# A change to a kernel

A Trainium2 kernel in raw Bass. Each change is traced through the code before it is run; then its result is given, and at the end why.

## The inputs

The reference program's inputs, by name, type and shape:

~~~text
x: float32 [100000, 64]
src: int32 [25000]
dst: int32 [25000]
edge_attr_32: float32 [25000, 32]
L0_gnn_W1: float32 [64, 128]
L0_gnn_b1: float32 [128]
L0_gnn_W2: float32 [128, 64]
L0_gnn_b2: float32 [64]
L1_gnn_W1: float32 [5, 64, 128]
L1_gnn_b1: float32 [5, 128]
L1_gnn_W2: float32 [5, 128, 64]
L1_gnn_b2: float32 [5, 64]
L1_gnn_We1: float32 [5, 32, 64]
L1_gnn_be1: float32 [5, 64]
L1_gnn_We2: float32 [5, 64, 64]
L1_gnn_be2: float32 [5, 64]
L1_gnn_res_w: float32 [5]
L1_gnn_dot_scale: float32 [5]
L1_gnn_ln_g: float32 [5, 64]
L1_gnn_ln_b: float32 [5, 64]
~~~

## The kernel

This version passes the check below. Parts that the changes do not touch are left out, as marked.

~~~python
import concourse.bass as bass
from concourse import mybir
from contextlib import ExitStack, contextmanager
fp32 = mybir.dt.float32
i32 = mybir.dt.int32
ALU = mybir.AluOpType
ACT = mybir.ActivationFunctionType
AX = mybir.AxisListType
N = 100000
E = 25000
F = 64
HID = 128
EF = 32
# ... lines 14 to 17 left out
P = 128
ET = 8
BE = ET * P
BODIES = -(-E // BE)
EP = BODIES * BE
GRP = BE // 2
LIVE = -(-(E - (BODIES - 1) * BE) // P)
TILES = EP // P
HT = TILES // 2
PADV = 131071
FAR = 1 << 20
ROWS = BODIES * P * 2 * ET
NB = 8
# ... lines 31 to 37 left out
CREDIT = 4
class Body:
# ... lines 40 to 46 left out
    def at(self, back, skip=0):
        return self.value(("at", back, skip), (self.layer - skip) * self.count + self.i + 1 + CREDIT - back)
    now = property(lambda self: self.at(0))
    prev = property(lambda self: self.at(1))
    older = property(lambda self: self.at(2))
# ... lines 52 to 56 left out
    def in2(self, m=1, more=0, skip=0):
        uses = (self.layer - skip) * ((self.count + 1 - self.u) // 2) + self.j * 2 + self.c // 2 + 1
        return self.value(("in2", m, more, skip), uses * (16 * m) + 16 * more)
    def in4(self, m=1, more=0, skip=0):
        uses = (self.layer - skip) * ((self.count + 3 - self.w) // 4) + self.j + self.c // 4 + 1
        return self.value(("in4", m, more, skip), uses * (16 * m) + 16 * more)
def staged(eng, count, *stages, layer=0):
    top = max(ahead for ahead, _ in stages)
    def beside(c, j, lo, hi):
        bodies = {}
        for ahead, step in stages:
            if lo <= c + ahead < hi:
                if ahead not in bodies:
                    bodies[ahead] = Body(eng, c + ahead, j, count, layer)
                step(bodies[ahead])
    turns = (count - top) // 4
    for c in range(-top, 0):
        beside(c, 0, 0, count)
    with eng.Fori(0, turns) as j:
        for c in range(4):
            beside(c, j, 0, count)
    for c in range(count - 4 * turns):
        beside(c, turns, 0, count - 4 * turns)
def wait_apart(eng, passed, *waits):
    for semaphore, value in waits:
        eng.wait_ge(semaphore, value)
    eng.sem_inc(passed, 1)
# ... lines 84 to 90 left out
def norm_moments(nc, dve, t, s, b, G, np_=P):
# ... lines 92 to 100 left out
def norm_rstd(nc, act, t, s, b, G, epsc, np_=P):
# ... lines 102 to 111 left out
def gnn_kernel(nc, x, src, dst, ea, l0w1, l0b1, l0w2, l0b2, w1, b1, w2, b2, we1, be1, we2, be2,
# ... lines 113 to 115 left out
    agg_d = dram("agg_d", (N + P, F), fp32)
    x1_d = dram("x1_d", (N, F), fp32)
    map_d = dram("map_d", (N, 1), i32)
    src_d = dram("src_d", (EP + 2,), i32)
    dst_d = dram("dst_d", (EP + 2,), i32)
    ea_d = dram("ea_d", (EP, EF), fp32)
    eat_d = dram("eat_d", (BODIES, 2 * EF, GRP), fp32)
    flag_d = dram("flag_d", (EP,), fp32)
    st_d = dram("st_d", (2 * BODIES * P, 2 * ET * F), fp32)
# ... lines 125 to 127 left out
    with ctx:
        def sb(name, shape, dt=fp32):
            return ctx.enter_context(nc.sbuf_tensor(name, shape, dt))
        def pool_sem(name):
            return ctx.enter_context(nc.semaphore(name))
# ... lines 133 to 151 left out
        dsti = sb("dsti", [P, TILES], i32)
        srci = sb("srci", [P, TILES], i32)
        lasti = sb("lasti", [P, TILES], i32)
        srcf = sb("srcf", [P, TILES])
        rowi = sb("rowi", [P, TILES], i32)
        pidx = sb("pidx", [P, 2, TILES], i32)
        flags = sb("flags", [P, BODIES * GRP])
        PS = [ctx.enter_context(nc.psum_tensor(f"bank{i}", [P, 512], fp32)) for i in range(6)]
        PS2 = ctx.enter_context(nc.psum_tensor("banks67", [P, 1024], fp32))
# ... lines 161 to 165 left out
def semaphores(nc, prefix, clear=True):
    mine = []
    with ExitStack() as held:
        def sem(name):
            mine.append(held.enter_context(nc.semaphore(prefix + name)))
            return mine[-1]
        yield sem
        if clear:
            with nc.Block() as block:
                @block.sync
                def _(sp):
                    for k in mine:
# ... lines 178 to 188 stand in the diff
            return ctx.enter_context(nc.sbuf_tensor(name, shape, dt))
        mapfill = sb("mapfill", [CP, N // CP], i32)
        padi = sb("padi", [1, EP - E + 1], i32)
        prec = sb("prec", [1, 1], i32)
        cur = sb("cur", [HT, 2, P], i32)
        prv = sb("prv", [HT, 2, P], i32)
        gt = sb("gt", [HT, 2 * P])
        gtm = sb("gtm", [HT, 1])
        unsorted_i = sb("unsorted_i", [1, 1], i32)
        allkeys = sb("allkeys", [P, EP], i32)
        edgef = sb("edgef", [P, TILES])
# ... lines 200 to 206 left out
        s_ranki = sb("s_ranki", [P, 1], i32)
        s_listi = sb("s_listi", [P, 1], i32)
        s_srci = sb("s_srci", [P, 1], i32)
        s_dsti = sb("s_dsti", [P, 1], i32)
        s_ea = sb("s_ea", [P, EF])
        filled = sem("filled")
        weights_in = sem("weights_in")
        zeroed = sem("zeroed")
        padded = sem("padded")
        copied = sem("copied")
# ... lines 217 to 227 left out
        passed = sem("pool_passed")
        ranked = sem("ranked")
        keys_in, tile_in, moved = (v["pool_sem"](k) for k in ("keys_in", "tile_in", "moved"))
        block = ctx.enter_context(nc.Block())
        @block.sync
        def _(sp):
            sp.dma_start(dst_d[1:E + 1].rearrange("(a b) -> a b", a=8), dst.rearrange("(a b) -> a b", a=8)).then_inc(copied, 16)
            sp.dma_start(src_d[1:E + 1].rearrange("(a b) -> a b", a=8), src.rearrange("(a b) -> a b", a=8)).then_inc(copied, 16)
            sp.dma_start(ea_d[0:E, :].rearrange("(a b) f -> a (b f)", a=100), ea.rearrange("(a b) f -> a (b f)", a=100)).then_inc(copied, 16)
            sp.wait_ge(filled, 1)
            sp.dma_start(dst_d[E + 1:EP + 2].rearrange("(a b) -> a b", a=1), v_pad := padi[0:1, :]).then_inc(padded, 16)
            sp.dma_start(src_d[E + 1:EP + 2].rearrange("(a b) -> a b", a=1), v_pad).then_inc(padded, 16)
            sp.dma_start(dst_d[0:1].rearrange("(a b) -> a b", a=1), prec[:]).then_inc(padded, 16)
            sp.dma_start(src_d[0:1].rearrange("(a b) -> a b", a=1), prec[:]).then_inc(padded, 16)
            sp.wait_ge(filled, 2)
            sp.dma_start(ea_d[E:EP, :].rearrange("(a b) f -> a (b f)", a=100), flags[0:100, 0:(EP - E) // 100 * EF]).then_inc(zeroed, 16)
            sp.wait_ge(copied, 48)
            sp.wait_ge(padded, 64)
# ... lines 246 to 259 stand in the diff
                     (v["b10"][:], v["l0b1"].rearrange("(p o) -> p o", o=1)),
                     (rd[:, 0, :], v["res_w"].rearrange("(o l) -> o l", o=1).to_broadcast([P, L])),
                     (rd[:, 1, :], v["dot_scale"].rearrange("(o l) -> o l", o=1).to_broadcast([P, L]))]
            for h in (0, 1):
# ... lines 264 to 285 left out
        def _(pool):
# ... lines 287 to 300 left out
            with pool.If(unsorted > 0):
                pool.dma_start(allkeys[:], dst_d[1:EP + 1].rearrange("(o e) -> o e", o=1).to_broadcast([P, EP])).then_inc(keys_in, 16)
# ... lines 303 to 306 left out
                def move(lo, n, np_):
# ... lines 308 to 311 left out
                    pool.dma_start(s_ea[0:np_, :], ea[bass.ds(lo, np_), :]).then_inc(tile_in, 16)
                    wait_apart(pool, passed, (tile_in, n * 48), (ranked, n))
                    for to, at, of in ((dst_d.rearrange("(e o) -> e o", o=1), s_listi, s_dsti),
                                       (src_d.rearrange("(e o) -> e o", o=1), s_listi, s_srci), (ea_d, s_ranki, s_ea)):
                        pool.indirect_dma_start(out=to, out_offset=bass.IndirectOffsetOnAxis(ap=at[0:np_, 0:1], axis=0),
                                                in_=of[0:np_, :], in_offset=None).then_inc(moved, 16)
# ... lines 318 to 323 left out
        def _(dve):
# ... lines 325 to 333 left out
            nc.vector.memset(prec[:], -1).then_inc(filled, 1)
            nc.vector.memset(mapfill[:], FAR)
            nc.vector.memset(flags[:], 0.0).then_inc(filled, 1)
# ... lines 337 to 342 left out
            nc.vector.tensor_copy(unsorted_i[:], PS[0][0:1, 0:1]).then_inc(flag_set, 1)
# ... lines 344 to 358 left out
            with dve.If(unsorted > 0):
                dve.wait_ge(keys_in, 16)
                dve.wait_ge(iotas, 1)
                def rank(t, n, np_):
# ... lines 363 to 367 left out
                    with dve.Fori(0, EP // CH) as c:
# ... lines 369 to 375 left out
                        nc.vector.tensor_tensor(s_lt[0:np_, :], s_lt[0:np_, :], s_eq[0:np_, :], ALU.add)
                        nc.vector.tensor_scalar(s_edge[:], s_edge[:], float(CH), None, ALU.subtract)
                        dve.drain()
                        nc.vector.tensor_reduce(s_sum[0:np_, :], s_lt[0:np_, :], AX.X, ALU.add)
                        dve.drain()
                        nc.vector.tensor_tensor(s_rank[0:np_, :], s_rank[0:np_, :], s_sum[0:np_, :], ALU.add)
                        dve.drain()
                    nc.vector.tensor_copy(s_ranki[:], s_rank[:])
                    nc.vector.tensor_scalar(s_listi[:], s_rank[:], 1.0, None, ALU.add).then_inc(ranked, 1)
# ... lines 385 to 389 left out
        def _(pe):
            pe.wait_ge(over, 1)
            pe.wait_ge(base_made, 2)
            nc.tensor.matmul(PS[0][0:1, 0:1], gtm[:, 0:1], v["onesc"][0:HT, 0:1], start=True, stop=True).then_inc(total, 1)
            pe.wait_ge(cen_set, 1)
# ... lines 395 to 404 stand in the diff
        raw = {k: sb(f"raw_{k}", [HT, 2, P], i32) for k in ("src", "cur", "prv", "nxt")}
        rowf = {k: sb(f"rowf_{k}", [HT, 2, P]) for k in ("src", "dst", "last", "eq", "flag")}
        srcbc = sb("srcbc", [P, 2, BE], i32)
        ean = sb("ean", [P, 2, ET, EF])
        eat = sb("eat", [2 * EF, 2, GRP])
        G = sb("fs_G", [P, 2, ET, F])
        H = sb("fs_H", [P, ET, F])
# ... lines 412 to 414 left out
        sc = sb("fs_sc", [P, ET])
        cnt = sb("fs_cnt", [P, ET])
        okm = sb("fs_okm", [P, ET])
        first = sb("fs_first", [P, ET])
# ... lines 419 to 439 stand in the diff
                                 "ea_turned", "eat_set", "copied", "added")
        s = {k: sem(k) for k in body_sems}
        passed, pe_passed = sem("pool_passed"), sem("pe_passed")
        block = ctx.enter_context(nc.Block())
        ea_v = ea_d.rearrange("(b a k p) f -> b a k p f", a=2, k=ET // 2, p=P)
        @block.sync
        def _(sp):
            for k in body_sems:
                sp.sem_inc(s[k], CREDIT)
            for h in (0, 1):
                lo, hi = h * EP // 2, (h + 1) * EP // 2
                for k, of, o in (("src", src_d, 1), ("cur", dst_d, 1), ("prv", dst_d, 0), ("nxt", dst_d, 2)):
                    sp.dma_start(raw[k][:, h, :], of[lo + o:hi + o].rearrange("(q j) -> q j", j=P)).then_inc(raw_in, 16)
            sp.dma_start(eat_d[0], flags[0:2 * EF, 0:GRP]).then_inc(eat_out[0], 16)
# ... lines 454 to 459 stand in the diff
            fv = flag_d.rearrange("(o b a c) -> o a b c", o=1, a=2, c=GRP)
            for a in (0, 1):
                sp.dma_start(flags[a * F:(a + 1) * F, :].rearrange("p (b c) -> p b c", c=GRP),
                             fv[:, a, :, :].to_broadcast([F, BODIES, GRP])).then_inc(flags_in, 16)
            def load(b):
                sp.wait_ge(s["eqs"], b.older)
                sp.dma_start(srcbc[:, b.u, :], src_d[bass.ds(b.i * BE + 1, BE)].rearrange("(o e) -> o e", o=1).to_broadcast([P, BE])).then_inc(src_in[b.u], 16)
                sp.wait_ge(s["ea_turned"], b.older)
                for a in (0, 1):
# ... lines 469 to 511 stand in the diff
            nc.scalar.preload_act_table_set(ACT_SET)
            def front(b):
                act.wait_ge(s["ea_turned"], b.now)
                act.wait_ge(eat_out[b.u], b.in2())
                nc.scalar.copy(eat[:, b.u, :], PS[3][0:2 * EF, 0:GRP]).then_inc(s["eat_set"], 1)
                norm_rstd(nc, act, t, s, b, ET, epsc)
                act.wait_ge(s["eat_set"], b.now)
                act.dma_start(eat_d[bass.ds(b.i, 1)].rearrange("o f c -> (o f) c"), eat[:, b.u, :]).then_inc(eat_out[b.u], 16)
            def back(b):
                act.wait_ge(s["selected"], b.now)
                act.wait_ge(s["added"], b.older)
                nc.scalar.copy(sums[:, b.u].rearrange("p k f -> p (k f)"), PS[4][:]).then_inc(s["summed"], 1)
            staged(act, BODIES, (0, back), (1, front))
            act.wait_ge(eat_out[0], 16 * ((BODIES + 1) // 2 + 1))
            act.wait_ge(eat_out[1], 16 * (BODIES // 2 + 1))
        @block.vector
        def _(dve):
            chain = [0]
            def link(ins):
# ... lines 531 to 537 stand in the diff
            nc.vector.tensor_copy(rowf["dst"][:], raw["cur"][:])
            nc.vector.tensor_tensor(rowf["flag"][:], raw["cur"][:], raw["prv"][:], ALU.is_equal)
            link(nc.vector.tensor_tensor(rowf["eq"][:], raw["cur"][:], raw["nxt"][:], ALU.is_equal))
            link(nc.vector.scalar_tensor_tensor(rowf["last"][:], rowf["eq"][:], float(FAR), rowf["dst"][:], ALU.mult, ALU.add))
            nc.vector.memset(junk[:], 0.0).then_inc(dchain, 1)
            chain[0] += 1
            dve.wait_ge(turned, 1)
            for to, n in ((srci, 0), (srcf, 0), (dsti, 1), (lasti, 2)):
                nb = BODIES
                last = nc.vector.tensor_copy(to[:].rearrange("p (b k a) -> p b a k", b=nb, a=2),
                                             PS[n][:, 0:TILES].rearrange("p (b a k) -> p b a k", b=nb, a=2))
            last.then_inc(lists, 1)
            dve.wait_ge(lists, 1)
            def front(b):
                nc.vector.tensor_copy(sc[:], srcf[:, bass.ds(b.i * ET, ET)]).then_inc(s["sc_set"], 1)
                dve.wait_ge(s["sc_set"], b.now)
                dve.wait_ge(src_in[b.u], b.in2())
                dve.wait_ge(s["selected"], b.prev)
                for k in range(ET):
                    at = (k % 2) * GRP + (k // 2) * P
                    last = nc.vector.tensor_scalar(eq[:, k, :], srcbc[:, b.u, at:at + P], sc[:, k:k + 1], None, ALU.is_equal)
                last.then_inc(s["eqs"], 1)
                dve.wait_ge(s["eqs"], b.now)
                for k in range(ET):
                    last = nc.vector.tensor_tensor_reduce(out=junk[:, k, :], in0=eq[:, k, :], in1=tril[:], scale=1.0, scalar=0.0,
                                                          op0=ALU.mult, op1=ALU.add, accum_out=cnt[:, k:k + 1])
                last.then_inc(s["cnts"], 1)
                nc.vector.tensor_scalar(okm[:], sc[:], float(N), None, ALU.is_lt).then_inc(s["oks"], 1)
                dve.wait_ge(s["cnts"], b.now)
                dve.wait_ge(s["oks"], b.now)
                nc.vector.scalar_tensor_tensor(first[:], cnt[:], 0.5, okm[:], ALU.is_lt, ALU.mult).then_inc(s["firsts"], 1)
                dve.wait_ge(s["firsts"], b.now)
                nc.vector.scalar_tensor_tensor(rel[:], sc[:], spare[:, 0:1], first[:], ALU.subtract, ALU.mult).then_inc(s["rels"], 1)
                dve.wait_ge(s["rels"], b.now)
                dve.wait_ge(s["added"], b.older)
                nc.vector.tensor_scalar(addi[:, b.u, :], rel[:], spare[:, 0:1], None, ALU.add).then_inc(s["addrs"], 1)
                dve.wait_ge(gathered[b.u], b.in2(8))
                norm_stats(nc, dve, t, s, b, G[:, b.u], 0, ET).then_inc(s["stats"], 1)
                norm_moments(nc, dve, t, s, b, ET)
                nc.vector.scalar_tensor_tensor(t["ctr"][:], over(t["tw"][:], F), -0.5, G[:, b.u], ALU.mult, ALU.add).then_inc(s["centred"], 1)
                dve.wait_ge(s["centred"], b.now)
                dve.wait_ge(s["rstd"], b.now)
                nc.vector.scalar_tensor_tensor(H[:], t["ctr"][:], 0.0, over(t["rs"][:], F), ALU.max, ALU.mult).then_inc(s["act_in"], 1)
            staged(dve, BODIES, (1, front))
        @block.tensor
        def _(pe):
            pe.wait_ge(dchain, 2)
            for n, k in enumerate(("src", "dst", "last")):
                for h in (0, 1):
                    last = nc.tensor.transpose(PS[n][:, h * HT:(h + 1) * HT], rowf[k][:, h, :], ident[0:HT, 0:HT])
            last.then_inc(turned, 1)
            def front(b):
                wait_apart(pe, pe_passed, (ea_in[b.u], b.in2(2)), (s["eat_set"], b.prev))
                for k in range(ET // 2):
                    last = nc.tensor.transpose(PS[3][0:2 * EF, k * P:(k + 1) * P],
                                               ean[:, b.u, 2 * k:2 * k + 2, :].rearrange("p a f -> p (a f)"), ident[:])
                last.then_inc(s["ea_turned"], 1)
            def back(b):
                pe.wait_ge(s["act_in"], b.now)
                pe.wait_ge(s["summed"], b.prev)
                for k in range(ET):
                    last = nc.tensor.matmul(PS[4][:, k * F:(k + 1) * F], eq[:, k, :], H[:, k, :], start=True, stop=True)
                last.then_inc(s["selected"], 1)
            staged(pe, BODIES, (0, back), (1, front))
# ... lines 602 to 608 stand in the diff
        def sb(name, shape, dt=fp32):
            return ctx.enter_context(nc.sbuf_tensor(name, shape, dt))
        X = sb("fm_X", [P, 4, NB, F])
        A = sb("fm_A", [P, 4, NB, F])
        H = sb("fm_H", [P, NB, F])
        HA = sb("fm_HA", [P, NB, F])
        HT_ = sb("fm_HT", [P, NB // 2 * P])
# ... lines 616 to 630 stand in the diff
        def rows(b):
            if isinstance(b.i, int) and b.i == FULL:
                return slice(FULL * BN, N), TAIL
            return bass.ds(b.i * BN, BN), P
        def nparts(b):
# ... lines 636 to 643 stand in the diff
                sp.dma_start(X[0:n, b.w], x[r, :].rearrange("(p g) f -> p g f", g=NB)).then_inc(x_in[b.w], 16)
                sp.dma_start(A[0:n, b.w], agg_d[r, :].rearrange("(p g) f -> p g f", g=NB)).then_inc(x_in[b.w], 16)
            def store(b):
                r, n = rows(b)
                sp.wait_ge(s["sum_set"], b.now)
                sp.dma_start(x1_d[r, :].rearrange("(p g) f -> p g f", g=NB), Y[0:n, b.u]).then_inc(y_out[b.u], 16)
            sp.wait_ge(yclear, 1)
            for u in (0, 1):
                sp.dma_start(x1_d[u * BN:(u + 1) * BN, :].rearrange("(p g) f -> p g f", g=NB), Y[:, u]).then_inc(y_out[u], 16)
                sp.wait_ge(y_out[u], 16)
            staged(sp, BLK, (3, load), (0, store))
            sp.wait_ge(y_out[0], 16 * (BLK // 2 + 1))
# ... lines 656 to 662 stand in the diff
                dve.wait_ge(x_in[b.w], b.in4(2))
                norm_stats(nc, dve, t, s, b, X[:, b.w], 0, NB, n).then_inc(s["stats"], 1)
                norm_moments(nc, dve, t, s, b, NB, n)
# ... lines 666 to 708 stand in the diff
            def rstd(b):
                norm_rstd(nc, act, t, s, b, NB, epsc, nparts(b))
            def turned(b):
                n = nparts(b)
                act.wait_ge(s["turned"], b.now)
                act.wait_ge(s["hidden"], b.prev)
                nc.scalar.copy(HT_[:, 0:4 * n], PS[0][:, 0:4 * n]).then_inc(s["turned_set"], 1)
            def back(b):
                n = nparts(b)
                act.wait_ge(s["hidden"], b.now)
                act.wait_ge(s["mlp"], b.prev)
                nc.scalar.activation(R[:, :, 0:4 * n], PS2[:].rearrange("p (a c) -> p a c", a=2)[:, :, 0:4 * n], ACT.Relu,
                                     bias=b10[:, 0:1]).then_inc(s["hidden_set"], 1)
            def out_turned(b):
                n = nparts(b)
                act.wait_ge(s["mlp"], b.now)
                act.wait_ge(s["natural"], b.prev)
                nc.scalar.activation(OT[:, 0:4 * n], PS[2][:, 0:4 * n], ACT.Identity, bias=b20[:, 0:1]).then_inc(s["out_set"], 1)
            staged(act, BLK, (0, back), (1, turned), (2, rstd), (0, out_turned))
        @block.tensor
        def _(pe):
            def turn(b):
                n = nparts(b)
                pe.wait_ge(s["with_sums"], b.now)
                pe.wait_ge(s["turned_set"], b.prev)
# ... lines 734 to 736 left out
                last.then_inc(s["turned"], 1)
            def up(b):
                n = nparts(b)
                pe.wait_ge(s["turned_set"], b.now)
                pe.wait_ge(s["hidden_set"], b.prev)
# ... lines 742 to 745 left out
            def back(b):
                n = nparts(b)
                pe.wait_ge(s["hidden_set"], b.now)
                pe.wait_ge(s["out_set"], b.prev)
# ... lines 750 to 752 left out
            def turn_back(b):
                n = nparts(b)
                pe.wait_ge(s["out_set"], b.now)
                pe.wait_ge(s["sum_set"], b.prev)
# ... lines 757 to 760 left out
def layers(nc, v):
    x1_d, map_d, st_d, st_rows, xd_d, eat_d, out = (v[k] for k in ("x1_d", "map_d", "st_d", "st_rows", "xd_d", "eat_d", "out"))
    ident, cen, avg, ceng, cenb, epsc, gcol, bcol = (v[k] for k in ("ident", "cen", "avg", "ceng", "cenb", "epsc", "gcol", "bcol"))
    wall, wcur, flags, srci, dsti, lasti, pidx = (v[k] for k in ("wall", "wcur", "flags", "srci", "dsti", "lasti", "pidx"))
    PS, PS2 = v["PS"], v["PS2"]
    NORMS = L + 1
    S2 = 2 * ET
    with semaphores(nc, "ly_", clear=False) as sem, ExitStack() as ctx:
        def sb(name, shape, dt=fp32):
            return ctx.enter_context(nc.sbuf_tensor("ly_" + name, shape, dt))
# ... lines 771 to 783 left out
        gi = sb("gi", [P, 4, S2], i32)
# ... lines 785 to 795 left out
        x1_in = [v["pool_sem"](f"x1_in{w}") for w in range(4)]
        xd_out = [sem(f"xd_out{w}") for w in range(4)]
        st_in = [sem(f"st_in{w}") for w in range(4)]
        looked = [v["pool_sem"](f"looked{w}") for w in range(4)]
# ... lines 800 to 802 left out
        scattered = [v["pool_sem"](f"scattered{u}") for u in (0, 1)]
        xn_in = [sem(f"xn_in{w}") for w in range(4)]
        on_out = [sem("on_out0"), sem("on_out1")]
        edge_sems = ("idx", "turned", "xt", "e_up", "e1", "e1_leaky", "hidden", "hb", "hb_leaky", "e_down", "e2", "mlp", "msg", "scan_a",
                     "shift_a", "carb", "scan_b", "shift_b", "car", "back", "sum", "scaled", "gained", "done")
# ... lines 808 to 823 left out
        passed, pe_passed = sem("pool_passed"), sem("pe_passed")
# ... lines 825 to 840 left out
        def _(sp):
# ... lines 842 to 849 left out
            for u in (0, 1):
                sp.dma_start(st_d[u * P:(u + 1) * P, :], NS[:, u].rearrange("p g f -> p (g f)")).then_inc(st_out[u], 16)
# ... lines 852 to 854 left out
            def load_ea(b):
                sp.wait_ge(s["e_up"], b.oldest)
                sp.dma_start(EAT[:, b.w, :], eat_d[bass.ds(b.i, 1)].rearrange("o f c -> (o f) c")).then_inc(ea_in[b.w], 16)
            def load_state(b):
                sp.wait_ge(s["centred"], b.oldest)
                sp.dma_start(ST[:, b.w].rearrange("p g f -> p (g f)"), st_d[before_rows(b), :]).then_inc(st_in[b.w], 16)
# ... lines 861 to 863 left out
            def load_targets(b):
                sp.wait_ge(sl["gone"], b.at(2, L - 1))
                sp.dma_start(XD[:, b.u].rearrange("p g f -> p (g f)"), xd_d[bass.ds(b.i * P, P), :]).then_inc(xd_in[b.u], 16)
            def store_targets(b):
                sp.wait_ge(x1_in[b.w], b.in4(S2))
                sp.dma_start(xd_d[bass.ds(b.i * P, P), :], X1[:, b.w, ET:, :].rearrange("p g f -> p (g f)")).then_inc(xd_out[b.w], 16)
            def store_state(b):
                sp.wait_ge(s["done"], b.now)
                sp.dma_start(st_d[state_rows(b), :], NS[:, b.u].rearrange("p g f -> p (g f)")).then_inc(st_out[b.u], 16)
# ... lines 873 to 875 left out
            def begin(l):
                for u in (0, 1):
                    sp.wait_ge(st_out[u], l * (16 * ((BODIES + 1 - u) // 2)) + 16)
                if isinstance(l, int):
                    for w in range(4):
                        sp.wait_ge(xd_out[w], 16 * ((BODIES + 3 - w) // 4) + 16)
# ... lines 882 to 886 left out
        def _(pool):
            pool.wait_ge(cleared, 1)
            def first_idx(b):
                pool.wait_ge(s0["centred"], b.oldest)
                nc.gpsimd.tensor_copy(gi[:, b.w, 0:ET], srci[:, bass.ds(b.i * ET, ET)])
                nc.gpsimd.tensor_copy(gi[:, b.w, ET:], dsti[:, bass.ds(b.i * ET, ET)]).then_inc(s["idx"], 1)
            def gather_x1(b):
                wait_apart(pool, passed, (s["idx"], b.now), (xd_out[b.w], b.in4()))
                for k in range(S2):
                    pool.indirect_dma_start(out=X1[:, b.w, k, :], out_offset=None, in_=x1_d,
                                            in_offset=bass.IndirectOffsetOnAxis(ap=gi[:, b.w, k:k + 1], axis=0),
                                            bounds_check=N - 1, oob_is_err=False).then_inc(x1_in[b.w], 16)
            def idx(b):
                pool.wait_ge(s["turned"], b.oldest)
                nc.gpsimd.tensor_copy(gi[:, b.w, 0:ET], pidx[:, bass.ds((b.layer + 1) % 2, 1), bass.ds(b.i * ET, ET)].rearrange("p o k -> p (o k)")).then_inc(s["idx"], 1)
            def look(b):
                wait_apart(pool, passed, (s["idx"], b.now), (st_in[b.w], b.in4(skip=1)))
                for k in range(ET):
                    pool.indirect_dma_start(out=ST[:, b.w, k, :], out_offset=None, in_=st_rows,
                                            in_offset=bass.IndirectOffsetOnAxis(ap=gi[:, b.w, k:k + 1], axis=0),
                                            bounds_check=2 * ROWS - 1, oob_is_err=False).then_inc(looked[b.w], 16)
            def last_idx(b):
                nc.gpsimd.tensor_copy(li[:, b.u, :], lasti[:, bass.ds(b.i * ET, ET)]).then_inc(sl["idx"], 1)
            def scatter(b):
                wait_apart(pool, passed, (sl["idx"], b.at(0, L - 1)), (sl["final"], b.at(0, L - 1)))
                for k in range(ET):
# ... lines 913 to 918 stand in the diff
                pool.wait_ge(weights, l + 1)
                if isinstance(l, int):
# ... lines 921 to 927 stand in the diff
                def step(b):
                    pe.wait_ge(*ready(b))
                    pe.wait_ge(s["e2"], b.now)
                    for k in range(ET // 2):
                        last = nc.tensor.transpose(EDGE_IN[:, k * P:(k + 1) * P],
                                                   ST[:, b.w, 2 * k:2 * k + 2, :].rearrange("p a f -> p (a f)"), ident[:])
                    last.then_inc(s["turned"], 1)
                return step
            turn_first = turn(lambda b: (s0["ready"], b.now))
            turn_next = turn(lambda b: (looked[b.w], b.in4(ET, skip=1)))
            def e_up(b):
                pe.wait_ge(ea_in[b.w], b.in4())
                pe.wait_ge(s["xt"], b.prev)
                nc.tensor.matmul(EDGE_IN[:], wcur[0:2 * EF, E1_C:E1_C + HID], EAT[:, b.w, :], start=True, stop=True).then_inc(s["e_up"], 1)
            def up(b):
                pe.wait_ge(s["xt"], b.now)
                pe.wait_ge(s["hb"], b.prev)
                for a in (0, 1):
                    last = nc.tensor.matmul(PS2[:, a * GRP:(a + 1) * GRP], wcur[a * F:(a + 1) * F, W1_C:W1_C + HID],
# ... lines 947 to 951 left out
            def down(b):
                pe.wait_ge(s["hb_leaky"], b.now)
                pe.wait_ge(s["sum"], b.prev)
# ... lines 955 to 963 left out
            def turn_back(b):
# ... lines 965 to 967 left out
                last.then_inc(s["back"], 1)
# ... lines 969 to 975 left out
            def n_c(q):
                def step(b):
                    if q:
                        pe.wait_ge(sn[("normed", q - 1)], b.now)
                        pe.wait_ge(*bank_free(q, b, "normed"))
                    else:
                        pe.wait_ge(sn["first"], b.now)
                    nc.tensor.matmul(CENTRED[PAIR[q]][:, 0:CC], cen[:] if q < 2 else ceng[:, q - 2, :], Y[:, q, :],
                                     start=True, stop=True).then_inc(sn[("centred", q)], 1)
                return step
            def n_v(q):
                def step(b):
                    pe.wait_ge(sn[("squared", q)], b.now)
                    pe.wait_ge(*bank_free(q, b, "log"))
                    if q == CHAIN_STEPS[0][0]:
                        pe.wait_ge(sn["sum"], b.of(AHEAD[NORMS - 1] - AHEAD[q] - 1))
                    nc.tensor.matmul(VAR[PAIR[q]][:, 0:CC], avg[:], SQ[:, PAIR[q], :], start=True, stop=True).then_inc(sn[("var", q)], 1)
# ... lines 993 to 1009 left out
        def _(act):
# ... lines 1011 to 1036 left out
            def n_q(q):
                def step(b):
                    act.wait_ge(sn[("centred", q)], b.now)
                    shift = 0.0 if q < 2 else cenb[:, q - 2:q - 1]
                    nc.scalar.activation(SQ[:, PAIR[q], :], CENTRED[PAIR[q]][:, 0:CC], ACT.Square, bias=shift).then_inc(sn[("squared", q)], 1)
                return step
            def n_r(q):
                def step(b):
                    act.wait_ge(sn[("var", q)], b.now)
                    nc.scalar.activation(LV[:, PAIR[q], :], VAR[PAIR[q]][:, 0:CC], ACT.Ln, bias=epsc[:, 0:1]).then_inc(sn[("log", q)], 1)
                    act.wait_ge(sn[("log", q)], b.now)
                    nc.scalar.activation(RV[:, PAIR[q], :], LV[:, PAIR[q], :], ACT.Exp, scale=-0.5).then_inc(sn[("rstd", q)], 1)
# ... lines 1049 to 1063 left out
        def _(dve):
# ... lines 1065 to 1104 left out
            def stats_sources(ready):
                def step(b):
                    dve.wait_ge(*ready(b))
                    dve.wait_ge(s["var"], b.prev)
                    norm_stats(nc, dve, t1, s, b, ST[:, b.w], 0, ET)
                return step
            def add_sums(b):
                dve.wait_ge(s["back"], b.now)
                nc.vector.tensor_tensor(ST[:, b.w, ET:, :].rearrange("p g f -> p (g f)"), EDGE_OUT[:],
                                        ST[:, b.w, ET:, :].rearrange("p g f -> p (g f)"), ALU.add).then_inc(s["sum"], 1)
            def norm_in(lo, G):
                def step(b):
                    dve.wait_ge(s["sum"], b.now)
                    for g in range(ET):
                        last = nc.vector.bn_stats(t1["st"][:, g + (ET if lo == 0 else 0), :], ST[:, b.w, ET + g, :])
                    last.then_inc(s["stats"], 1)
                    norm_moments(nc, dve, t1, s, b, G)
                return step
            def norm_centre(lo, G):
                def step(b):
                    nc.vector.scalar_tensor_tensor(t1["ctr"][:, 0:G], over(t1["tw"][:, 0:G], F), -0.5, ST[:, b.w, lo:, :],
                                                   ALU.mult, ALU.add).then_inc(s["centred"], 1)
# ... lines 1127 to 1129 left out
            def norm_scale(G):
                def step(b):
                    dve.wait_ge(s["centred"], b.now)
                    dve.wait_ge(s["rstd"], b.now)
                    nc.vector.tensor_tensor(zi[:, 0:G], t1["ctr"][:, 0:G], over(t1["rs"][:, 0:G], F), ALU.mult).then_inc(s["scaled"], 1)
                return step
            def norm_gain(G):
                def step(b):
                    dve.wait_ge(s["scaled"], b.now)
                    nc.vector.tensor_tensor(t1["ctr"][:, 0:G], zi[:, 0:G], row(G_C, G), ALU.mult).then_inc(s["gained"], 1)
# ... lines 1140 to 1150 left out
            def n_y(q):
                def step(b):
                    dve.wait_ge(sn[("rstd", q)], b.now)
                    shift = 0.0 if q < 2 else cenb[:, q - 2:q - 1]
                    nc.vector.scalar_tensor_tensor(Y[:, q + 1, :], CENTRED[PAIR[q]][:, 0:CC], shift, RV[:, PAIR[q], :],
                                                   ALU.add if q else ALU.max, ALU.mult).then_inc(sn[("normed", q)], 1)
# ... lines 1157 to 1168 left out
            ready = lambda b: (s0["ready"], b.now)
            found = lambda b: (looked[b.w], b.in4(ET, skip=1))
# ... lines 1171 to 1200 left out
~~~

## The check

Each version is built for the chip and then run in the instruction-level simulator with its race detector on. The run must end, and the outputs must be finite and agree with the reference within bounds. A version can fail by a data race, a semaphore race, a deadlock, NaN or inf, wrong values, a read of memory that it has not written, or a refusal by the build. The simulator fills memory that was never written with NaN and refuses most reads of bytes that still belong to an earlier tile. The race detector takes semaphore waits and drains, with what follows from them, as order. Queue order serves between TensorE's matmuls and transposes, except in the row-tile case below; on another engine it does not order a compute instruction's write after an earlier compute instruction's read, whatever the distance. It also counts as data races, when nothing orders them, two engines on one PSUM bank and 32-partition quadrant, reads included; two matmuls from different row tiles of one tiling mode into one bank and quadrant; and two Pool instructions in which different Q7 cores both read or both write the same 16 partitions, the cores being counted from each operand's start partition. A wait on an engine's compute instruction covers its earlier compute instructions. Most reads of SBUF or PSUM bytes last written under another tensor's name are refused, padding included.

## Change 1, to the kernel above

~~~diff
--- before.py
+++ after.py
@@ -178,11 +178,10 @@
                         sp.sem_clear(k)
 def setup_edges(nc, v):
     src, dst, ea = v["src"], v["dst"], v["ea"]
-    src_d, dst_d, ea_d, agg_d, map_d, st_d = (v[k] for k in ("src_d", "dst_d", "ea_d", "agg_d", "map_d", "st_d"))
+    src_d, dst_d, ea_d, map_d = (v[k] for k in ("src_d", "dst_d", "ea_d", "map_d"))
     ident, cen, avg, ceng, cenb = (v[k] for k in ("ident", "cen", "avg", "ceng", "cenb"))
     gcol, bcol, wall, wcur, rd, rds = (v[k] for k in ("gcol", "bcol", "wall", "wcur", "rd", "rds"))
     flags, PS, PS2 = v["flags"], v["PS"], v["PS2"]
-    AW = 12516
     CH = 1280
     with semaphores(nc, "") as sem, ExitStack() as ctx:
         def sb(name, shape, dt=fp32):
@@ -246,14 +245,8 @@
             for h in (0, 1):
                 sp.dma_start(cur[:, h, :], dst_d[1 + h * EP // 2:1 + (h + 1) * EP // 2].rearrange("(q j) -> q j", j=P)).then_inc(rows_in, 16)
                 sp.dma_start(prv[:, h, :], dst_d[h * EP // 2:(h + 1) * EP // 2].rearrange("(q j) -> q j", j=P)).then_inc(rows_in, 16)
-            agg_v = agg_d.rearrange("a f -> (a f)").rearrange("(c p b) -> c p b", c=4, p=P)
-            for c in range(4):
-                sp.dma_start(agg_v[c], flags[:, 0:AW]).then_inc(zeroed, 16)
             sp.dma_start(map_d.rearrange("(p b) o -> p (b o)", p=CP), mapfill[:]).then_inc(zeroed, 16)
-            st_v = st_d[BODIES * P:, :].rearrange("(c p) f -> c p f", p=P)
-            for c in range(BODIES):
-                sp.dma_start(st_v[c], flags[:, 0:2 * ET * F]).then_inc(zeroed, 16)
-            sp.wait_ge(zeroed, 96 + 16 * BODIES)
+            sp.wait_ge(zeroed, 32)
         @block.scalar
         def _(act):
             loads = [(v["w10"][0:F, :], v["l0w1"]), (v["w10"][F:P, :], v["l0w1"]), (v["w20"][:], v["l0w2"]),
@@ -395,10 +388,12 @@
             pe.wait_ge(setup_done, 1)
             nc.tensor.matmul(PS[1][:, 0:L], cen[:], bcol[:], start=True, stop=True).then_inc(cenb_mm, 1)
 def first_sums(nc, v):
-    x, agg_d, map_d, src_d, dst_d, ea_d, eat_d, flag_d = (v[k] for k in ("x", "agg_d", "map_d", "src_d", "dst_d", "ea_d", "eat_d", "flag_d"))
+    x, agg_d, st_d, src_d, dst_d, ea_d, eat_d, flag_d = (v[k] for k in ("x", "agg_d", "st_d", "src_d", "dst_d", "ea_d", "eat_d", "flag_d"))
     ident, tril, spare, epsc, flags = (v[k] for k in ("ident", "tril", "spare", "epsc", "flags"))
-    dsti, srci, lasti, srcf, rowi, pidx = (v[k] for k in ("dsti", "srci", "lasti", "srcf", "rowi", "pidx"))
+    dsti, srci, lasti, srcf = (v[k] for k in ("dsti", "srci", "lasti", "srcf"))
     PS = v["PS"]
+    CLEARS = 16
+    AW = (N + P) * F // CLEARS // P
     with semaphores(nc, "fs_") as sem, ExitStack() as ctx:
         def sb(name, shape, dt=fp32):
             return ctx.enter_context(nc.sbuf_tensor(name, shape, dt))
@@ -419,21 +414,22 @@
         rel = sb("fs_rel", [P, ET])
         addi = sb("fs_addi", [P, 2, ET], i32)
         gi = sb("fs_gi", [P, 2, ET], i32)
-        mapi = sb("fs_mapi", [P, 2, ET], i32)
-        mapv = sb("fs_mapv", [P, 2, ET], i32)
+        zeros = sb("fs_zeros", [P, AW])
         t = norm_tiles(sb, ET, "fs")
         raw_in = sem("raw_in")
         cast = sem("cast")
         dchain = sem("dchain")
         turned = sem("turned")
         lists = sem("lists")
+        zeros_set = sem("zeros_set")
+        agg_zeroed = sem("agg_zeroed")
+        st_zeroed = sem("st_zeroed")
         flags_out = sem("flags_out")
         flags_in = sem("flags_in")
         src_in = [sem("src_in0"), sem("src_in1")]
         ea_in = [sem("ea_in0"), sem("ea_in1")]
         eat_out = [sem("eat_out0"), sem("eat_out1")]
         gathered = [v["pool_sem"](f"gathered{u}") for u in (0, 1)]
-        mapped = [v["pool_sem"](f"mapped{u}") for u in (0, 1)]
         one_added = [v["pool_sem"](f"one_added{k}") for k in range(ET)]
         g_clear = sem("g_clear")
         body_sems = NORM_SEMS + ("sc_set", "eqs", "cnts", "oks", "firsts", "rels", "addrs", "act_in", "selected", "summed",
@@ -454,6 +450,10 @@
             sp.wait_ge(eat_out[0], 16)
             sp.dma_start(eat_d[1], flags[0:2 * EF, 0:GRP]).then_inc(eat_out[1], 16)
             sp.wait_ge(eat_out[1], 16)
+            sp.wait_ge(zeros_set, 1)
+            agg_v = agg_d.rearrange("a f -> (a f)").rearrange("(c p b) -> c p b", c=CLEARS, p=P)
+            for c in range(CLEARS):
+                sp.dma_start(agg_v[c], zeros[:]).then_inc(agg_zeroed, 16)
             sp.wait_ge(dchain, 3)
             sp.dma_start(flag_d.rearrange("(h q j) -> q h j", h=2, j=P), rowf["flag"][:]).then_inc(flags_out, 16)
             sp.wait_ge(flags_out, 16)
@@ -469,43 +469,42 @@
                     sp.dma_start(ean[:, b.u].rearrange("p (k a) f -> p a k f", a=2)[:, a],
                                  ea_d[bass.ds(b.i * BE + a * GRP, GRP), :].rearrange("(k p) f -> p k f", p=P)).then_inc(ea_in[b.u], 16)
             staged(sp, BODIES, (1, load))
+            st_v = st_d[BODIES * P:, :].rearrange("(c p) f -> c p f", p=P)
+            for c in range(BODIES):
+                sp.dma_start(st_v[c], zeros[:, 0:2 * ET * F]).then_inc(st_zeroed, 16)
             sp.wait_ge(flags_in, 32)
+            sp.wait_ge(st_zeroed, 16 * BODIES)
         @block.gpsimd
         def _(pool):
             pool.wait_ge(lists, 1)
             pool.wait_ge(g_clear, 1)
             def ready(b):
-                nc.gpsimd.tensor_copy(gi[:, b.u, :], dsti[:, bass.ds(b.i * ET, ET)])
-                nc.gpsimd.tensor_copy(mapi[:, b.u, :], lasti[:, bass.ds(b.i * ET, ET)])
-                nc.gpsimd.tensor_copy(mapv[:, b.u, :], rowi[:, bass.ds(b.i * ET, ET)]).then_inc(s["copied"], 1)
-                wait_apart(pool, passed, (s["copied"], b.now), (s["act_in"], b.older))
+                pool.wait_ge(s["act_in"], b.older)
+                nc.gpsimd.tensor_copy(gi[:, b.u, :], dsti[:, bass.ds(b.i * ET, ET)]).then_inc(s["copied"], 1)
+                wait_apart(pool, passed, (s["copied"], b.now))
             def ready_to_add(b):
+                pool.wait_ge(agg_zeroed, 16 * CLEARS)
                 wait_apart(pool, passed, (s["addrs"], b.now), (s["summed"], b.now))
             def add_one(k):
                 def step(b):
                     pool.indirect_dma_start(out=agg_d, out_offset=bass.IndirectOffsetOnAxis(ap=addi[:, b.u, k:k + 1], axis=0),
                                             in_=sums[:, b.u, k, :], in_offset=None, compute_op=ALU.add).then_inc(one_added[k], 16)
-                    pool.indirect_dma_start(out=map_d, out_offset=bass.IndirectOffsetOnAxis(ap=mapi[:, b.u, k:k + 1], axis=0),
-                                            in_=mapv[:, b.u, k:k + 1], in_offset=None,
-                                            bounds_check=N - 1, oob_is_err=False).then_inc(mapped[b.u], 16)
-                return step
-            def gather_two(k):
-                def step(b):
-                    for kk in (2 * k, 2 * k + 1):
-                        pool.indirect_dma_start(out=G[:, b.u, kk, :], out_offset=None, in_=x,
-                                                in_offset=bass.IndirectOffsetOnAxis(ap=gi[:, b.u, kk:kk + 1], axis=0),
-                                                bounds_check=N - 1, oob_is_err=False).then_inc(gathered[b.u], 16)
+                return step
+            def gather_one(k):
+                def step(b):
+                    pool.indirect_dma_start(out=G[:, b.u, k, :], out_offset=None, in_=x,
+                                            in_offset=bass.IndirectOffsetOnAxis(ap=gi[:, b.u, k:k + 1], axis=0),
+                                            bounds_check=N - 1, oob_is_err=False).then_inc(gathered[b.u], 16)
                 return step
             def landed(k):
                 def step(b):
                     wait_apart(pool, passed, (one_added[k], b.value("adds", (b.i + 1) * 16)))
                 return step
             def all_added(b):
-                pool.wait_ge(mapped[b.u], b.in2(8))
                 pool.sem_inc(s["added"], 1)
-            steps = [(1, ready), (0, ready_to_add)]
+            steps = [(2, ready), (0, ready_to_add)]
             for k in range(ET):
-                steps += [(0, add_one(k))] + [(1, gather_two(k))] * (k < ET // 2) + [(0, landed(k))]
+                steps += [(0, add_one(k)), (2, gather_one(k)), (0, landed(k))]
             staged(pool, BODIES, *steps, (0, all_added))
         @block.scalar
         def _(act):
@@ -531,7 +530,7 @@
                 chain[0] += 1
                 ins.then_inc(dchain, 1)
                 dve.wait_ge(dchain, chain[0])
-            nc.vector.memset(pidx[:], FAR)
+            nc.vector.memset(zeros[:], 0.0).then_inc(zeros_set, 1)
             nc.vector.memset(G[:], 0.0).then_inc(g_clear, 1)
             dve.wait_ge(raw_in, 128)
             nc.vector.tensor_copy(rowf["src"][:], raw["src"][:])
@@ -602,7 +601,7 @@
 def first_mlp(nc, v):
     x, agg_d, map_d, x1_d = (v[k] for k in ("x", "agg_d", "map_d", "x1_d"))
     ident, epsc, w10, w20, b10, b20 = (v[k] for k in ("ident", "epsc", "w10", "w20", "b10", "b20"))
-    srci, pidx, PS, PS2 = v["srci"], v["pidx"], v["PS"], v["PS2"]
+    srci, lasti, rowi, pidx, PS, PS2 = (v[k] for k in ("srci", "lasti", "rowi", "pidx", "PS", "PS2"))
     BN = P * NB
     BLK = FULL + 1
     with semaphores(nc, "fm_") as sem, ExitStack() as ctx:
@@ -616,15 +615,17 @@
         OT = sb("fm_OT", [P, 512])
         R = sb("fm_R", [P, 2, 512])
         Y = sb("fm_Y", [P, 2, NB, F])
-        pi = sb("fm_pi", [P, 2, 2], i32)
-        pv = sb("fm_pv", [P, 2, 2], i32)
+        pi = sb("fm_pi", [P, 2, ET], i32)
+        pv = sb("fm_pv", [P, 2, ET], i32)
         t = norm_tiles(sb, NB, "fm")
         x_in = [sem(f"x_in{w}") for w in range(4)]
         y_out = [sem("y_out0"), sem("y_out1")]
+        mapped = [v["pool_sem"](f"mapped{u}") for u in (0, 1)]
         looked = [v["pool_sem"](f"fm_looked{u}") for u in (0, 1)]
         body_sems = NORM_SEMS + ("act_in", "with_sums", "turned", "turned_set", "hidden", "hidden_set", "mlp", "out_set", "natural", "sum_set")
         s = {k: sem(k) for k in body_sems}
-        looking = sem("looking")
+        map_sems = ("map_idx", "map_sent", "look_idx", "looked_set")
+        s |= {k: sem(k) for k in map_sems}
         passed = sem("pool_passed")
         yclear = sem("yclear")
         block = ctx.enter_context(nc.Block())
@@ -636,8 +637,8 @@
             return TAIL if isinstance(b.i, int) and b.i == FULL else P
         @block.sync
         def _(sp):
-            for k in body_sems:
-                sp.sem_inc(s[k], CREDIT)
+            for k in s.values():
+                sp.sem_inc(k, CREDIT)
             def load(b):
                 r, n = rows(b)
                 sp.wait_ge(s["sum_set"], b.oldest)
@@ -656,7 +657,6 @@
             sp.wait_ge(y_out[1], 16 * (BLK // 2 + 1))
         @block.vector
         def _(dve):
-            nc.vector.memset(pv[:], FAR)
             nc.vector.memset(Y[:], 0.0).then_inc(yclear, 1)
             def front(b):
                 n = nparts(b)
@@ -666,43 +666,47 @@
                 nc.vector.scalar_tensor_tensor(t["ctr"][0:n], over(t["tw"][0:n], F), -0.5, X[0:n, b.w], ALU.mult, ALU.add).then_inc(s["centred"], 1)
                 dve.wait_ge(s["centred"], b.now)
                 dve.wait_ge(s["rstd"], b.now)
-                dve.wait_ge(s["with_sums"], b.prev)
                 nc.vector.scalar_tensor_tensor(H[0:n], t["ctr"][0:n], 0.0, over(t["rs"][0:n], F), ALU.max, ALU.mult).then_inc(s["act_in"], 1)
+            def add_sums(b):
+                n = nparts(b)
+                dve.wait_ge(s["act_in"], b.now)
+                dve.wait_ge(s["turned"], b.prev)
+                nc.vector.tensor_tensor(HA[0:n], H[0:n], A[0:n, b.w], ALU.add).then_inc(s["with_sums"], 1)
             def back(b):
                 n = nparts(b)
                 dve.wait_ge(s["natural"], b.now)
                 dve.wait_ge(y_out[b.u], b.in2())
                 nc.vector.tensor_tensor(Y[0:n, b.u].rearrange("p g f -> p (g f)"), PS[3][0:n, :],
                                         X[0:n, b.w].rearrange("p g f -> p (g f)"), ALU.add).then_inc(s["sum_set"], 1)
-            staged(dve, BLK, (2, front), (0, back))
+            staged(dve, BLK, (2, front), (0, back), (2, add_sums))
         @block.gpsimd
         def _(pool):
-            pool.wait_ge(yclear, 1)
-            def front(b):
-                n = nparts(b)
-                pool.wait_ge(s["act_in"], b.now)
-                pool.wait_ge(s["turned"], b.prev)
-                nc.gpsimd.tensor_tensor(HA[0:n], H[0:n], A[0:n, b.w], ALU.add).then_inc(s["with_sums"], 1)
-            def look(tiles, slot, n):
-                nc.gpsimd.tensor_copy(pi[:, slot, :], srci[:, tiles]).then_inc(looking, 1)
-                nc.gpsimd.memset(pv[:, slot, :], FAR).then_inc(looking, 1)
-                wait_apart(pool, passed, (looking, n * 3 - 1))
-                for k in (0, 1):
-                    pool.indirect_dma_start(out=pv[:, slot, k:k + 1], out_offset=None, in_=map_d,
-                                            in_offset=bass.IndirectOffsetOnAxis(ap=pi[:, slot, k:k + 1], axis=0),
-                                            bounds_check=N - 1, oob_is_err=False).then_inc(looked[slot], 16)
-            def found(tiles, slot, n, uses):
-                pool.wait_ge(looked[slot], uses)
-                nc.gpsimd.tensor_copy(pidx[:, 0, tiles], pv[:, slot, :]).then_inc(looking, 1)
-                pool.wait_ge(looking, n * 3)
-            def look_b(b):
-                look(bass.ds(b.i * 2, 2), b.u, b.i + 1)
-            def found_b(b):
-                found(bass.ds(b.i * 2, 2), b.u, b.i + 1, b.in2(2))
-            staged(pool, BLK, (0, look_b), (2, front), (0, found_b))
-            for i in range(BLK, TILES // 2):
-                look(slice(2 * i, 2 * i + 2), i % 2, i + 1)
-                found(slice(2 * i, 2 * i + 2), i % 2, i + 1, 32 * (i // 2 + 1))
+            def fill_map(b):
+                pool.wait_ge(s["map_sent"], b.older)
+                nc.gpsimd.tensor_copy(pi[:, b.u, :], lasti[:, bass.ds(b.i * ET, ET)])
+                nc.gpsimd.tensor_copy(pv[:, b.u, :], rowi[:, bass.ds(b.i * ET, ET)]).then_inc(s["map_idx"], 1)
+                wait_apart(pool, passed, (s["map_idx"], b.now))
+                for k in range(ET):
+                    pool.indirect_dma_start(out=map_d, out_offset=bass.IndirectOffsetOnAxis(ap=pi[:, b.u, k:k + 1], axis=0),
+                                            in_=pv[:, b.u, k:k + 1], in_offset=None,
+                                            bounds_check=N - 1, oob_is_err=False).then_inc(mapped[b.u], 16)
+            def filled(b):
+                pool.wait_ge(mapped[b.u], b.in2(ET))
+                pool.sem_inc(s["map_sent"], 1)
+            def look(b):
+                pool.wait_ge(s["looked_set"], b.older)
+                nc.gpsimd.tensor_copy(pi[:, b.u, :], srci[:, bass.ds(b.i * ET, ET)])
+                nc.gpsimd.memset(pv[:, b.u, :], FAR).then_inc(s["look_idx"], 1)
+                wait_apart(pool, passed, (s["look_idx"], b.now))
+                for k in range(ET):
+                    pool.indirect_dma_start(out=pv[:, b.u, k:k + 1], out_offset=None, in_=map_d,
+                                            in_offset=bass.IndirectOffsetOnAxis(ap=pi[:, b.u, k:k + 1], axis=0),
+                                            bounds_check=N - 1, oob_is_err=False).then_inc(looked[b.u], 16)
+            def found(b):
+                pool.wait_ge(looked[b.u], b.in2(ET))
+                nc.gpsimd.tensor_copy(pidx[:, 0, bass.ds(b.i * ET, ET)], pv[:, b.u, :]).then_inc(s["looked_set"], 1)
+            staged(pool, BODIES, (1, fill_map), (0, filled))
+            staged(pool, BODIES, (1, look), (0, found))
         @block.scalar
         def _(act):
             nc.scalar.preload_act_table_set(ACT_SET)
@@ -913,6 +917,7 @@
                     pool.indirect_dma_start(out=out, out_offset=bass.IndirectOffsetOnAxis(ap=li[:, b.u, k:k + 1], axis=0),
                                             in_=XD[:, b.u, k, :], in_offset=None,
                                             bounds_check=N - 1, oob_is_err=False).then_inc(scattered[b.u], 16)
+            def scattered_all(b):
                 pool.wait_ge(scattered[b.u], b.in2(ET, skip=L - 1))
                 pool.sem_inc(sl["gone"], 1)
             def begin(l):
@@ -921,7 +926,7 @@
                     for u in (0, 1):
                         pool.wait_ge(on_out[u], 16 * (L - 1) * ((BODIES + 1 - u) // 2) + 16)
             all_layers(pool, begin, [(3, first_idx), (3, gather_x1)], [(3, idx), (3, look)],
-                       [(3, idx), (3, look), (0, last_idx), (0, scatter)])
+                       [(0, last_idx), (0, scatter), (3, idx), (3, look), (0, scattered_all)])
         @block.tensor
         def _(pe):
             def turn(ready):
~~~

### Trace

1. The diff in order.
 - `setup_edges`: loses the `agg_d` and `st_d` clears and `AW`; the last wait becomes `zeroed` 32.
 - `first_sums` names: `CLEARS`, `AW`, tile `zeros`, and semaphores `zeros_set`, `agg_zeroed`, `st_zeroed` come in; `mapi`, `mapv`, `mapped` go.
 - `first_sums` sync: clears `agg_d` before the loads and `st_d` after them.
 - `first_sums` Pool: no map scatter; `ready` and the gathers run 2 bodies ahead; `act_in` is waited before the copy into `gi`.
 - `first_sums` DVE: memset of `zeros` replaces memset of `pidx`.
 - `first_mlp`: `pi` and `pv` widen to ET; `mapped` and four map semaphores appear, with credit; `HA` add moves from Pool to DVE; Pool scatters the map, then looks it up.
 - `layers`: last-layer Pool order becomes `last_idx`, `scatter`, `idx`, `look`, `scattered_all`.

2. Setup count. Remaining `zeroed` increments are the `ea_d` padding (16) and `map_d` (16), total 32. Block exit still follows both. `flags` keeps its memset for the `ea_d` and `eat_d` reads.

3. Clear shapes. `agg_d` holds 100128*64 = 6408192 elements; over 16 that is 400512, over 128 it is 3129 exactly. `st_d[3200:]` has 3200 rows of 1024, 25 chunks of 128, and `zeros[:, 0:1024]` fits in 3129. `zeros` takes 12516 bytes per partition. Setup held `allkeys` of 102400 bytes beside the persistent tiles, and the printed `first_sums` tiles are far smaller, so space is not near a limit.

4. Does an add meet an uncleared row? DVE writes `zeros` whole, increments `zeros_set`, sync waits 1 and issues 16 DMAs, each +16 on `agg_zeroed`. Pool waits `16 * CLEARS` = 256, the full total, before any add. The Trainium skill's DMA page says only the full count means landed. That is what is waited. `st_d` is waited at 400 before the block ends.

5. Gathers two ahead with two `G` slots. Is `G[:, 0]` overwritten while body 0 is in use? Prologue: `ready(0)` needs `act_in` >= 3 and `ready(1)` needs 4, both from the credit. Iteration 0: `ready(2)` needs 5, meaning `act_in(0)`. DVE increments that after `gathered[0]` >= 128 and after the `centred` wait covering its last read of `G`. The same wait stands before `gi[:, 0]` is rewritten, and `act_in(0)` implies the body-0 gathers finished reading their offsets. Middle, i=12: `ready(14)` needs 17 = 4 + 13. Last: 25 bodies, top 2, 5 turns, tail of 5; iteration 22 gathers body 24, whose in2 is 13*128 = 1664. `gathered[u]` cannot rise early, because the next gather on u follows the DVE's wait.

6. Can step 5's new wait lock? Pool iteration i needs `act_in(i)`. DVE `front(i)` needs `gathered(i)` (issued in iteration i-2), `added(i-2)` (end of iteration i-2), `selected(i-1)` (needs `act_in(i-1)` and `summed(i-2)`), and `rstd(i)`. ACT reaches `rstd(i)` after `back(i-1)`, needing `selected(i-1)` and `added(i-3)`. PE reaches `front(i)` after `back(i-1)`. Nothing asks for Pool iteration i or later. `added` is incremented after the last `landed`, so `addi` and `sums` stay protected; adds remain serial.

7. The DVE add. `front` lost `dve.wait_ge(s["with_sums"], b.prev)`. Does the write of `H` for body n race with `add_sums(n-1)` reading it on the same engine? Queue order would not serve. In `front(n)`, though, `dve.wait_ge(s["centred"], b.now)` waits for a DVE instruction issued after `add_sums(n-1)`, and such a wait covers the earlier ones. Closed. `HA` is protected by `turned` b.prev, `H` read by `act_in` b.now, `A` by `x_in` in4(2) = 32 per use in `front`. `A` is reloaded only after `sum_set` of an older body, later in DVE order than its add.

8. Order of stages front(c+2), back(c), add_sums(c+2). `back(c)` needs `natural(c)`, which rests on `with_sums(c)` from iteration c-2. `add_sums(c+2)` needs `turned(c+1)`, resting on `with_sums(c+1)` from iteration c-1. ACT's `rstd(c+2)` comes after `turned(c+1)`, also satisfied. PE's stage list is left out; with `turn` one ahead, matching ACT's `turned`, no cycle forms. Body 97 reached through the register runs on 128 partitions in `add_sums`, as `front` does; rows 84 to 127 of `A` hold the earlier load in that slot, written and unneeded.

9. Map scatter. Body 0 waits `map_sent` 3, body 1 waits 4, both credit. Body 2 waits 5, after `filled(0)` saw `mapped[0]` >= 128. So `pi` and `pv` are rewritten only after their DMAs end. `map_idx` 5 for body 0 needs credit and increment together, whichever comes first. Top 1 gives 6 turns and a tail that runs `filled(24)`. Do simultaneous scatters write one row? `last` adds FAR unless the next destination differs, so each node below N appears once; padding is out of bounds.

10. Does `look` read `map_d` early? Every `filled` has run on Pool before `look(0)`, so both `mapped` semaphores are complete. `look(n)` waits `looked_set` n+3, that is `found(n-2)`, before rewriting `pi` and `pv`. `memset` fills `pv` before the gather, via `look_idx`. Columns 0 to 199 of `pidx[:, 0]` are all written, so its removed memset is not missed. `pidx[:, 1]` is read in even layers; FAR there would have skipped every lookup in them, so its real writer lies in unprinted lines. `rowi` likewise has its writer elsewhere, before this block.

11. The last two `found` copies increment `looked_set` with no wait before the clearing block. Order there rests on Block exit. The printed lines do not show its form; each phase hands tiles to the next across it.

12. Last layer. `li[:, u]` is rewritten after `scattered_all(b-2)`, so that DMA is done. New constraint: `look(b+3)` now follows the wait for `final(b)`. That locks only if `final(b)` needs `looked(b+3)`. Consumers at most two ahead need only `looked(b+2)`, issued in iteration b-1. The stage lists are left out; ST has four slots, with lookups three ahead, which fits closer consumers. `gone(b)` came after `look(b+3)` before too, so the wait for `st_in` meets no new order there.

13. Forecast. No certain fault was found. The riskiest new access is the write of `H` after `add_sums` on DVE, closed by the `centred` b.now wait; the gather into `G` two ahead is closed by `act_in` b.older. Residual doubt lies with the unprinted stage lists in `layers` (a lock) and the unwaited last copies into `pidx`. A pass is expected.

Verdict before the run: it passes the check (chance of passing: 77 in 100).

### Result

The version passed the check.

## Why change 1 passed

A near version failed with a data race:

~~~text
RaceCondition: Single-core race (core 0)
WRITE(fs_gi) without proper synchronization with prior op READ(fs_gi) that updates gathered0 to 16, but this WRITE only waited on gathered0 >= 0.
Prior Instruction I-669 :  PL DMACopy out=[dt.float32@fs_G_set:[[1024, 128], [1, 64]]] in=[dt.float32@in_x_dram_set:[[64, 100000], [1, 64]], dt.int32@fs_gi_set:[[16, 128], [1, 1]], R[Pool_val_99999_667]] queue=qPoolDynamic mode=Copy oob_is_err=False cce_op=AluOpType.bypass single_packet=False ant_dge_precooked=False  update:S[gathered0]+=16
[cut]
~~~

From that version to this one:

~~~diff
--- before.py
+++ after.py
@@ -480,6 +480,7 @@
             pool.wait_ge(g_clear, 1)
             def ready(b):
+                pool.wait_ge(s["act_in"], b.older)
                 nc.gpsimd.tensor_copy(gi[:, b.u, :], dsti[:, bass.ds(b.i * ET, ET)]).then_inc(s["copied"], 1)
-                wait_apart(pool, passed, (s["copied"], b.now), (s["act_in"], b.older))
+                wait_apart(pool, passed, (s["copied"], b.now))
             def ready_to_add(b):
                 pool.wait_ge(agg_zeroed, 16 * CLEARS)
~~~

The place most easily broken is the offset tile `gi`. It has two slots, and `ready` now runs two bodies ahead, so Pool rewrites `gi[:, 0]` for body 2 at the start of iteration 0. The body 0 gathers may still be reading their offsets from that slot. `pool.wait_ge(s["act_in"], b.older)` stands before the copy and asks for 5 there, which is the credit of 4 plus body 0's increment. DVE gives that increment only after `dve.wait_ge(gathered[b.u], b.in2(8))`, which is 128, so all eight gathers have landed.

In the near version that wait stood in `wait_apart`, after the copy. Its message names this pair: a WRITE of `fs_gi` against I-669, the gather that raises `gathered0` to 16, with the write having waited on only `gathered0 >= 0`. I-669 is the first increment of that semaphore, so the body 2 copy is the likely writer.

The kernel before the change also copied ahead of the `act_in` wait, but ran one body ahead. There the previous iteration's wait on `summed` already implied `act_in`, and so the finished gathers of the body whose slot was reused.

The rule comes from the message and the check: a compute instruction's write needs order after the completion of the earlier DMA that reads its bytes, from semaphore waits or drains and what follows from them. The Trainium skill's page "DMA: Bandwidth & Descriptors" likewise makes the completion semaphore the ordering, full count only.

On a chip. No chip run of this version is shown, and a pass in the simulator leaves that open.

The trace in hindsight. The forecast was right. Step 5 decided it: it placed the `act_in` wait before the rewrite of `gi[:, 0]`, and traced 5 at body 2 and 17 at body 14 back to finished gathers. The last count, 13*128 = 1664, holds. 

The pass settles in the simulator the doubts left open: the unwaited last `found` copies in step 11, the missing PE stage list in step 8, the outside writers of `rowi` and `pidx[:, 1]` in step 10, and the possible lock in `layers` in step 12. Those steps rested partly on left-out lines, and step 12 on an assumption about how far ahead the consumers run.

To carry over. When a stage that refills a double-buffered index tile is moved from one body ahead to two, check that a wait implying completion of the DMAs that read the old slot stands before the refill itself, not only before the next DMA; the order that covered it at the shorter distance may no longer reach.
